# A change to a kernel

A Trainium2 kernel in raw Bass for eight cores. Each change is traced through the code before it is run; then its result is given, and at the end why.

## The inputs

From the reference program:

~~~python
kernel_name = 'mk_metaformer_d1_conv_nhwc512_r4_8652d1'
~~~

The reference program's inputs, by name, type and shape, before any split over the cores:

~~~text
x: float32 [32, 56, 56, 128]
L0_conv_w1: float32 [1, 1, 128, 64]
L0_conv_g1: float32 [64]
L0_conv_b1: float32 [64]
L0_conv_m1: float32 [64]
L0_conv_v1: float32 [64]
L0_conv_w2: float32 [3, 3, 2, 64]
L0_conv_g2: float32 [64]
L0_conv_b2: float32 [64]
L0_conv_m2: float32 [64]
L0_conv_v2: float32 [64]
L0_conv_w3: float32 [1, 1, 64, 128]
L0_conv_g3: float32 [128]
L0_conv_b3: float32 [128]
L0_conv_m3: float32 [128]
L0_conv_v3: float32 [128]
L0_ffn_Wa: float32 [3, 40, 40]
L0_ffn_ba: float32 [3, 40]
L0_ffn_Ws: float32 [3, 40, 40]
L0_ffn_bs: float32 [3, 40]
~~~

## The kernel

This version passes the check below. Parts that the changes do not touch are left out, as marked.

~~~python
from contextlib import ExitStack
import numpy as np
import concourse.bass as bass
from concourse import mybir
F32 = mybir.dt.float32
BF16 = mybir.dt.bfloat16
ALU = mybir.AluOpType
ACT = mybir.ActivationFunctionType
AX_X = mybir.AxisListType.X
P = 128
CORES = 8
BATCH_ALL, HEIGHT, WIDTH, C = 32, 56, 56, 128
BATCH = BATCH_ALL // CORES
CM = 64
HALF = CM // 2
PAIRS = BATCH // 2
NJ, NQ = 7, 8
NPAIR = (NJ + 1) // 2
NK, NO = 4, 2
RING = HEIGHT // (NK * NO)
GROUPS = PAIRS * RING
NT = NJ * P
NH = NT // NO
WPAD = 2
WROW = NJ * NQ * 2
WSLOT = WPAD + WROW
WLEN = RING * NK * WSLOT + 2 * WPAD
WIN_ROWS = (1, 2, 0, 3)
GE = 40
UNITS = 3
U0 = GE + 1
U1 = GE + 2
FW = 32
FB = UNITS * FW
NB = 3
NOUT = 6
YROWS = 32
YSTEP = 11
NIBBLE = 16
BN_EPS = 0.001
LN1_EPS, LN2_EPS = 1e-6, 1e-5
ROUND = float(2 ** 23)
BIG = float(2 ** 100)
F_NIB, F_HI, F_MID, F_LO, F_ONE, F_OFF = 0, 9, 15, 19, 21, 24
BEHIND = 5
ACT_TILES, ACT_FIRST, FIRST = 3, 2, 5
BASE_TILES, LAST_TILES, LAST = 1, 0, 4
LAST_FREE = 3
WARM = 6
KEEP_WARM = 5
STEPS = GROUPS + 12
FILLED, DRAINS = 6, 14
N_VAR = 1
N_LN = N_VAR + 4
N_RS = 3
N_FEAT = 17
F_READ = 5
N_POST = 10
K_ID, K_W16, K_IOTA, K_EPS, K_NHALF, K_PART = 0, 128, 176, 192, 206, 207
K_END = K_PART + 3
E_BN = K_END
E_W1 = E_BN + 4 * 4
EARLY = E_W1 + CM
L_V2 = 0
L_W3 = L_V2 + 2 * 3 * 2 * HALF
L_L0 = L_W3 + C
L_L1 = L_L0 + 2 * 2 * U0
L_L2 = L_L1 + 2 * UNITS * U1
LATE = L_L2 + (2 * NB - 1) * YROWS
def build(nc, x, early, late, out):
    ctx = ExitStack()
    with ctx:
        def sb(name, shape, dt=F32):
            return ctx.enter_context(nc.sbuf_tensor(name, shape, dt))
        def sem(name):
            return ctx.enter_context(nc.semaphore(name))
# ... lines 77 to 107 left out
        o_sb = sb("o_sb", [P, RING, NJ, C])
        feat = sb("feat", [P, RING, NB * FB], BF16)
        picks = sb("picks", [P, RING, NJ, 2])
        stats = sb("stats", [P, RING, 2, 2 * NPAIR, 3])
        rs_sb = sb("rs_sb", [P, RING, 4, 2 * NJ])
        std = sb("std", [P, 2 * NJ])
        inv = sb("inv", [P, 2 * NJ])
        half_sq = sb("half_sq", [P, 2 * NJ])
        near_one = sb("near_one", [P, 2 * NJ])
        veps = sb("veps", [P, RING, 2 * NJ])
        tvar = sb("tvar", [P, NJ])
        thr = sb("thr", [P, NJ])
        cen = sb("cen", [P, NJ, 2])
        yv = sb("yv", [P, NJ, 2])
        flags = sb("flags", [P, NJ, 64], BF16)
        hits = sb("hits", [P, NJ, 3 * NIBBLE], BF16)
        first_bf = sb("first_bf", [P, 3 * NIBBLE], BF16)
        best = sb("best", [P, NJ, 3])
        some = sb("some", [P, NJ, 3])
        rest = sb("rest", [P, NJ, 2])
        notadd = sb("notadd", [P, NJ])
        ft_sb = sb("ft_sb", [FB, 2, NB * P], BF16)
        h0_sb = sb("h0_sb", [UNITS * U0, 3, 4 * P])
        h1_sb = sb("h1_sb", [UNITS * U1, 5 * P])
        yt_sb = sb("yt_sb", [NB * YROWS, P])
        both = sb("both", [P, NJ, 3, 2])
        ysel = sb("ysel", [P, NJ, 3])
# ... lines 135 to 139 left out
        pt = ctx.enter_context(nc.psum_tensor("pt", [P, 1024], F32))
        p3 = ctx.enter_context(nc.psum_tensor("p3", [P, 1024], F32))
        p1 = ctx.enter_context(nc.psum_tensor("p1", [P, 512], F32))
        p2 = ctx.enter_context(nc.psum_tensor("p2", [P, 512], F32))
        ph0 = ctx.enter_context(nc.psum_tensor("ph0", [P, 512], F32))
        pm = ctx.enter_context(nc.psum_tensor("pm", [P, 512], F32))
        ph1 = pm
        pyt = p1[0:NB * YROWS, 0:P]
        py = pt[:, NT:NT + NB * YROWS]
# ... lines 149 to 156 left out
        setup_steps = sem("setup_steps")
# ... lines 158 to 161 left out
        std_ready = sem("std_ready")
        rs_steps = sem("rs_steps")
        z_ready = sem("z_ready")
        zt_psum = sem("zt_psum")
        zt_ready = sem("zt_ready")
        c1_psum = sem("c1_psum")
        win_ready = sem("win_ready")
        c2_psum = sem("c2_psum")
        h2_ready = sem("h2_ready")
        c3_psum = sem("c3_psum")
        x1_steps = sem("x1_steps")
        feat_steps = sem("feat_steps")
        ft_psum = sem("ft_psum")
        ft_ready = sem("ft_ready")
        h0_psum = sem("h0_psum")
        h0_ready = sem("h0_ready")
        h1_psum = sem("h1_psum")
        h1_ready = sem("h1_ready")
        yt_psum = sem("yt_psum")
        yt_ready = sem("yt_ready")
        y_psum = sem("y_psum")
        base_ready = sem("base_ready")
        base_act_ready = sem("base_act_ready")
        z_act_ready = sem("z_act_ready")
        post_steps = sem("post_steps")
        BN3_DIAG = 3
        CONV3_SETUP = BN3_DIAG + 1 + 2 * NO
        N_SETUP = CONV3_SETUP + 9 + UNITS + 2
        N_BN = 5
        N_CLEARED = 7
        BN_SCALE1, BN_SCALE2, BN_SCALE3 = 0, 2, 3
        def at(g, count, stage, *part):
            if 0 <= g < count:
                stage(g, *part)
        def base_tiles(g):
            return LAST_TILES if g >= GROUPS - LAST else BASE_TILES
        def act_tiles(g):
            return ACT_FIRST if 1 <= g < FIRST else ACT_TILES
        def feature_rows(g):
            return (p2 if g >= GROUPS - LAST_FREE else ph0)[0:FB, 0:NB * P // 2].bitcast(BF16)
        def layer0_bank(g, c):
            return p3[:, 512:1024] if c == 1 and g >= GROUPS - LAST_FREE else ph0
        with nc.Block() as block:
            @block.sync
            def _(sp):
                def load(g):
                    pair, v = divmod(g, RING)
                    if g >= RING:
                        sp.wait_ge(x1_steps, 2 * (g - RING + 1))
                    if g == 2:
                        sp.dma_start(late_sb[:], late).then_inc(late_loaded, 16)
                    sp.dma_start(x_sb[:, v].rearrange("p j c -> p (j c)"), x[g]).then_inc(x_loaded[v], 16)
                def copy_rows(g):
                    pair, v = divmod(g, RING)
                    sp.wait_ge(win_ready, 2 * g + 2)
                    k = NK * v
                    n = NK - 1 if v == RING - 1 else NK
                    sp.dma_start(win[CM:CM + HALF, :, WSLOT * (k + 1):WSLOT * (k + 1 + n)],
                                 win[HALF:CM, :, WSLOT * k:WSLOT * (k + n)]).then_inc(rows_copied[v], 16)
                    n = 1 if v == 0 else 0
                    sp.dma_start(win[CM + HALF:P, :, WSLOT * (k - 1 + n):WSLOT * (k + NK - 1)],
                                 win[0:HALF, :, WSLOT * (k + n):WSLOT * (k + NK)]).then_inc(rows_copied[v], 16)
                def store(g):
                    pair, v = divmod(g, RING)
                    sp.wait_ge(post_steps, N_POST * (g + 1))
                    sp.dma_start(out[g], o_sb[:, v].rearrange("p j c -> p (j c)")).then_inc(out_stored[v], 16)
                for step in range(STEPS):
                    if step < FILLED:
                        at(step, GROUPS, load)
                        at(step - 4, GROUPS, copy_rows)
                    elif step < DRAINS:
                        at(step, GROUPS, load)
                        at(step - 4, GROUPS, copy_rows)
                        at(step - 11, GROUPS, store)
                    else:
                        at(step - 4, GROUPS, copy_rows)
                        at(step - 11, GROUPS, store)
                for v in range(RING):
                    sp.wait_ge(out_stored[v], 16 * PAIRS)
            @block.tensor
            def _(pe):
                def warm_up(_):
                    for n in range(WARM):
                        nc.tensor.matmul(pm[:].rearrange("p (n c) -> p n c", c=P), ones[:], ones[:, None, :].to_broadcast([P, 4, P]),
                                         start=True, stop=True)
                def keep_warm(_):
                    nc.tensor.matmul(pm[:, 0:2 * P].rearrange("p (n c) -> p n c", c=P), ones[:], ones[:, None, :].to_broadcast([P, 2, P]),
                                     start=True, stop=True)
# ... lines 250 to 252 left out
                def spread_conv3(_):
                    pe.wait_ge(setup_steps, BN3_DIAG)
                    nc.tensor.matmul(p3[:, 0:2 * C], ones[:], diag[:], start=True, stop=True).then_inc(bn3_psum, 1)
                def transpose(g):
                    v = g % RING
                    pe.wait_ge(z_ready, g + 1)
                    pe.wait_ge(z_act_ready, g + 1)
                    if g >= 1:
                        pe.wait_ge(zt_ready, g)
                    shown = g - 8
                    if shown >= 0:
                        pe.wait_ge(post_steps, N_POST * shown + 1)
                    for j in range(NJ):
                        last = nc.tensor.transpose(pt[:, P * j:P * j + P], z_sb[:, v, j], ident)
                    last.then_inc(zt_psum, 1)
# ... lines 268 to 304 left out
                def conv3(g):
                    v = g % RING
                    pe.wait_ge(h2_ready, 2 * (g + 1))
                    if g == 0:
                        pe.wait_ge(setup_steps, CONV3_SETUP)
                    if g >= 1:
                        pe.wait_ge(x1_steps, 2 * g - 1)
                    for j in range(NJ):
                        for o in range(NO):
                            last = nc.tensor.matmul(p3[CM * o:CM * o + CM, P * j:P * j + P], h2_sb[:, j, o], w3_sb[:, o],
                                                    start=True, stop=True)
                    last.then_inc(c3_psum, 1)
                def features(g):
                    v = g % RING
                    pe.wait_ge(feat_steps, N_FEAT * (g + 1))
                    if g == 0:
                        pe.wait_ge(setup_steps, N_SETUP)
                    if g >= GROUPS - LAST_FREE:
                        pe.wait_ge(h2_ready, 2 * GROUPS)
                        pe.wait_ge(ft_ready, g)
                    elif g >= 1:
                        pe.wait_ge(h0_ready, 3 * g)
                    for b in range(NB):
                        last = nc.tensor.transpose(feature_rows(g)[:, P * b:P * b + P], feat[:, v, FB * b:FB * b + FB], ident_bf[:])
                    last.then_inc(ft_psum, 1)
                def cols(c):
                    return (0, 2 * P) if c < 2 else (2 * P, P)
                def layer0(g, c):
# ... lines 333 to 347 left out
                def layer1(g, c):
                    if c == 0 and g >= 1:
                        pe.wait_ge(h1_ready, 2 * g)
                    if c == 2:
                        pe.wait_ge(h1_ready, 2 * g + 1)
                    pe.wait_ge(h0_ready, 3 * g + c + 1)
                    lo, n = cols(c)
                    first = 2 * P if c == 1 else 0
                    for p in range(2):
                        last = nc.tensor.matmul(ph1[0:UNITS * U1, first:first + n], l1_sb[:, p], h0_sb[:, c, n * p:n * p + n],
                                                start=(p == 0), stop=(p == 1))
                    last.then_inc(h1_psum, 1)
# ... lines 360 to 372 left out
                def outputs(g):
                    v = g % RING
                    pe.wait_ge(yt_ready, g + 1)
                    if g >= 1:
                        pe.wait_ge(post_steps, N_POST * (g - 1) + 1)
                    t = min(g + 7, GROUPS - 1)
                    if t >= 0:
                        pe.wait_ge(zt_ready, t + 1)
                    nc.tensor.transpose(py, yt_sb[:], ident[0:NB * YROWS, 0:NB * YROWS]).then_inc(y_psum, 1)
# ... lines 382 to 425 left out
            def _(act):
                act.dma_start(early_sb[:], early).then_inc(early_loaded, 16)
                act.wait_ge(warm_ready, 1)
                nc.scalar.activation(warm[:], warm[:], ACT.Sqrt)
                def zt_out(g):
                    v = g % RING
                    act.wait_ge(zt_psum, g + 1)
                    if g >= RING:
                        act.wait_ge(c1_psum, g - RING + 1)
                    nc.scalar.copy(zt_sb[:, v].rearrange("p j t -> p (j t)"), pt[:, 0:NT]).then_inc(zt_ready, 1)
                def win_out(g, h):
                    v = g % RING
                    if h == 0:
                        act.wait_ge(c1_psum, g + 1)
                        if g == 0:
                            act.wait_ge(bn_folded, N_BN)
                            act.wait_ge(rings_cleared, N_CLEARED)
                        if g >= RING - 1:
                            act.wait_ge(c2_psum, g - RING + 2)
                    block = slice(CM * h, CM * h + CM)
                    dst = win[0:CM, h, WSLOT * NK * v:WSLOT * NK * (v + 1)].rearrange("p (k a) -> p k a", a=WSLOT)[:, :, WPAD:]
# ... lines 447 to 449 left out
                def h2_out(g):
                    v = g % RING
                    act.wait_ge(c2_psum, g + 1)
                    if g >= 1:
                        act.wait_ge(c3_psum, g)
                    for o in range(NO):
                        rows = slice(CM * o, CM * o + CM)
                        nc.scalar.activation(h2_sb[rows, :, o].rearrange("p j (a k) -> p j a k", k=NK),
                                             p2[rows, 0:NH].rearrange("p (k j a) -> p j a k", k=NK, j=NJ), ACT.Relu,
                                             scale=bn_scale[rows, BN_SCALE2:BN_SCALE2 + 1],
                                             bias=bn_bias[rows, BN_SCALE2:BN_SCALE2 + 1]).then_inc(h2_ready, 1)
                def normalise_act(g, part):
                    v = g % RING
                    if part == 0:
                        act.wait_ge(rs_steps, N_RS * (g + 1))
                        if g >= RING:
                            act.wait_ge(x1_steps, 2 * (g - RING + 1))
                    for j in range(1) if part == 0 else range(1, act_tiles(g)):
                        last = nc.scalar.activation(z_sb[:, v, j], x_sb[:, v, j], ACT.Identity,
                                                    scale=rs_sb[:, v, 0, j:j + 1], bias=rs_sb[:, v, 1, j:j + 1])
                    if part == 1:
                        last.then_inc(z_act_ready, 1)
                def base_act(g, part):
                    v = g % RING
                    w = (v + BEHIND) % RING
                    if part == 0:
                        act.wait_ge(rs_steps, N_RS * (g + BEHIND + 1))
                        act.wait_ge(feat_steps, N_FEAT * g + F_READ)
                    half = (base_tiles(g) + 1) // 2
                    for j in range(half) if part == 0 else range(half, base_tiles(g)):
                        nc.scalar.activation(o_sb[:, v, j], o_sb[:, v, j], ACT.Identity,
                                             scale=rs_sb[:, w, 2, NJ + j:NJ + j + 1],
                                             bias=rs_sb[:, w, 1, NJ + j:NJ + j + 1]).then_inc(base_act_ready, 1)
                def ft_out(g):
                    v = g % RING
                    act.wait_ge(ft_psum, g + 1)
                    if g >= 2:
                        act.wait_ge(h0_psum, 3 * (g - 1))
                    nc.scalar.copy(ft_sb[:, g % 2], feature_rows(g)).then_inc(ft_ready, 1)
                def h0_out(g, c):
                    v = g % RING
                    n = 4 * P if c < 2 else 2 * P
                    act.wait_ge(h0_psum, 3 * g + c + 1)
                    if g >= 1:
                        act.wait_ge(h1_psum, 3 * (g - 1) + c + 1)
                    nc.scalar.activation(h0_sb[:, c, 0:n], layer0_bank(g, c)[0:UNITS * U0, 0:n], ACT.Relu).then_inc(h0_ready, 1)
                def h1_out(g, part):
                    lo, n = ((0, 4 * P), (4 * P, P))[part]
                    act.wait_ge(h1_psum, 3 * g + 2 + part)
                    if g >= 1:
                        act.wait_ge(yt_psum, g)
                    nc.scalar.activation(h1_sb[:, lo:lo + n], ph1[0:UNITS * U1, 0:n], ACT.Relu).then_inc(h1_ready, 1)
                def yt_out(g):
                    v = g % RING
                    act.wait_ge(yt_psum, g + 1)
                    if g >= 1:
                        act.wait_ge(y_psum, g)
                    nc.scalar.copy(yt_sb[:], pyt).then_inc(yt_ready, 1)
                def roots(n):
                    w = n % RING
                    act.wait_ge(ln_steps, N_LN * n + N_VAR)
                    nc.scalar.activation(std[:], veps[:, w], ACT.Sqrt).then_inc(std_ready, 1)
                for step in range(STEPS):
# ... lines 513 to 555 left out
            def _(pool):
                nc.gpsimd.memset(ones[:], 1.0).then_inc(rings_cleared, 1)
                pads = win[:, :, WSLOT:-WSLOT - 2 * WPAD].rearrange("p h (k a) -> p h k a", a=WSLOT)[:, :, :, 0:WPAD]
                nc.gpsimd.memset(pads, 0.0).then_inc(rings_cleared, 1)
                nc.gpsimd.memset(win[:, :, 0:WSLOT], 0.0).then_inc(rings_cleared, 1)
                nc.gpsimd.memset(win[:, :, -WSLOT - 2 * WPAD:], 0.0).then_inc(rings_cleared, 1)
                nc.gpsimd.memset(feat[:], 0.0).then_inc(rings_cleared, 1)
                nc.gpsimd.memset(h2_sb[:], 0.0).then_inc(rings_cleared, 1)
                nc.gpsimd.memset(l0_sb[:], 0.0).then_inc(rings_cleared, 1)
                pool.wait_ge(early_loaded, 16)
                gain, shift, mean, var = (bn_sb[:, n] for n in range(4))
                nc.gpsimd.tensor_scalar(bn_tmp[:], var, 1.0, BN_EPS, ALU.mult, ALU.add).then_inc(bn_folded, 1)
                pool.wait_ge(bn_folded, 1)
                nc.gpsimd.tensor_tensor(bn_bias[:], bn_tmp[:], neg_half.to_broadcast([P, 4]), ALU.pow).then_inc(bn_folded, 1)
                pool.wait_ge(bn_folded, 2)
                nc.gpsimd.tensor_tensor(bn_scale[:], bn_bias[:], gain, ALU.mult).then_inc(bn_folded, 1)
                pool.wait_ge(bn_folded, 3)
                nc.gpsimd.tensor_tensor(bn_tmp[:], bn_scale[:], mean, ALU.mult).then_inc(bn_folded, 1)
                pool.wait_ge(bn_folded, 4)
                nc.gpsimd.tensor_tensor(bn_bias[:], shift, bn_tmp[:], ALU.subtract).then_inc(bn_folded, 1)
                def scales(n):
                    w = n % RING
                    pool.wait_ge(ln_steps, N_LN * (n + 1))
                    nc.gpsimd.tensor_scalar(rs_sb[:, w, 3].rearrange("p (n j) -> p n j", n=2), stats[:, w, :, 0:NJ, 1], -1.0, 1.0,
                                            ALU.mult, ALU.mult).then_inc(rs_steps, 1)
                    nc.gpsimd.tensor_scalar(rs_sb[:, w, 2], rs_sb[:, w, 0], 1.0, 1.0, ALU.mult, ALU.add).then_inc(rs_steps, 1)
                    pool.wait_ge(rs_steps, N_RS * n + 1)
                    nc.gpsimd.tensor_tensor(rs_sb[:, w, 1], rs_sb[:, w, 0], rs_sb[:, w, 3], ALU.mult).then_inc(rs_steps, 1)
                def base_pool(g, part):
                    v = g % RING
                    w = (v + BEHIND) % RING
                    if part == 0:
                        pool.wait_ge(rs_steps, N_RS * (g + BEHIND + 1))
                        pool.wait_ge(feat_steps, N_FEAT * g + F_READ)
                    first = base_tiles(g)
                    half = (first + NJ) // 2
                    for j in range(first, half) if part == 0 else range(half, NJ):
                        last = nc.gpsimd.tensor_scalar(o_sb[:, v, j], o_sb[:, v, j], rs_sb[:, w, 2, NJ + j:NJ + j + 1],
                                                       rs_sb[:, w, 1, NJ + j:NJ + j + 1], ALU.mult, ALU.add)
                    if part == 1:
                        last.then_inc(base_ready, 1)
                def normalise(g):
                    v = g % RING
                    pool.wait_ge(rs_steps, N_RS * (g + 1))
                    if g >= RING:
                        pool.wait_ge(x1_steps, 2 * (g - RING + 1))
                    pool.nop(nofuse=True)
                    for j in range(act_tiles(g), NJ):
                        last = nc.gpsimd.tensor_scalar(z_sb[:, v, j], x_sb[:, v, j], rs_sb[:, v, 0, j:j + 1],
                                                       rs_sb[:, v, 1, j:j + 1], ALU.mult, ALU.add)
                    last.then_inc(z_ready, 1)
                for step in range(STEPS):
                    if step < FILLED:
                        at(step, GROUPS + BEHIND, scales)
                        at(step, GROUPS, normalise)
                    elif step < DRAINS:
                        at(step - 8, GROUPS, base_pool, 1)
                        at(step, GROUPS + BEHIND, scales)
                        at(step, GROUPS, normalise)
                        at(step - 7, GROUPS, base_pool, 0)
                    else:
                        at(step - 8, GROUPS, base_pool, 1)
                        at(step, GROUPS + BEHIND, scales)
                        at(step - 7, GROUPS, base_pool, 0)
            @block.vector
            def _(dve):
                nc.vector.memset(warm[:], 1.0).then_inc(warm_ready, 1)
                nc.vector.memset(stats[:], 0.0).then_inc(setup_steps, 1)
                dve.wait_ge(setup_steps, 1)
                def fold_conv3(_):
                    dve.wait_ge(bn_folded, N_BN)
                    nc.vector.tensor_scalar(diag[:, 0:C], ident, bn_scale[:, BN_SCALE3:BN_SCALE3 + 1], None, ALU.mult).then_inc(setup_steps, 1)
                    nc.vector.tensor_scalar(diag[:, C:2 * C], ident, bn_bias[:, BN_SCALE3:BN_SCALE3 + 1], None, ALU.mult).then_inc(setup_steps, 1)
                def split_conv3(_):
                    k = BN3_DIAG
                    dve.wait_ge(late_loaded, 16)
                    dve.wait_ge(rings_cleared, N_CLEARED)
                    dve.wait_ge(bn3_psum, 1)
                    nc.vector.tensor_tensor(w3_sb[:], w3_raw[:, None, :].to_broadcast([P, NO, C]),
                                            p3[:, None, 0:C].to_broadcast([P, NO, C]), ALU.mult).then_inc(setup_steps, 1)
                    dve.wait_ge(setup_steps, k + 1)
                    for o in range(NO):
                        row = CM * (1 - o)
                        nc.vector.tensor_copy(w3_sb[row:row + 1, o], p3[row:row + 1, C:2 * C]).then_inc(setup_steps, 1)
                        nc.vector.memset(h2_sb[row:row + 1, :, o], 1.0).then_inc(setup_steps, 1)
                def split_layer0(_):
                    k = CONV3_SETUP
                    nc.vector.tensor_copy(ident_bf[:], ident).then_inc(setup_steps, 1)
                    nc.vector.tensor_copy(first_bf[:], first_hit).then_inc(setup_steps, 1)
                    dve.wait_ge(rings_cleared, N_CLEARED)
                    ones_cols = feat[:].rearrange("p v (t f) -> p v t f", f=FW)[:, :, 0:NJ, F_ONE:F_ONE + 3]
                    for v in range(RING):
                        last = nc.vector.memset(ones_cols[:, v], 1.0)
                    last.then_inc(setup_steps, 1)
                    part, wide, src = l0_part, l0_rest, l0_raw
                    pick = [kc[0:FB, K_PART + n:K_PART + n + 1] for n in range(3)]
                    nc.vector.tensor_copy(part[:, 0], src).then_inc(setup_steps, 1)
                    dve.wait_ge(setup_steps, k + 4)
                    nc.vector.tensor_tensor(wide[:], src, part[:, 0], ALU.subtract).then_inc(setup_steps, 1)
                    dve.wait_ge(setup_steps, k + 5)
                    nc.vector.tensor_copy(part[:, 1], wide[:]).then_inc(setup_steps, 1)
                    dve.wait_ge(setup_steps, k + 6)
                    nc.vector.tensor_tensor(part[:, 2], wide[:], part[:, 1], ALU.subtract).then_inc(setup_steps, 1)
                    dve.wait_ge(setup_steps, k + 7)
                    nc.vector.tensor_scalar(wide[:], part[:, 0], pick[0], None, ALU.mult).then_inc(setup_steps, 1)
                    dve.wait_ge(setup_steps, k + 8)
                    nc.vector.scalar_tensor_tensor(wide[:], part[:, 1], pick[1], wide[:], ALU.mult, ALU.add).then_inc(setup_steps, 1)
                    dve.wait_ge(setup_steps, k + 9)
                    to = [(FW * t, l0_sb[FW * t:FW * t + FW, 0:2, :, U0 * t:U0 * t + U0].rearrange("p a s n -> p (a s) n"), 0, 4) for t in range(UNITS)]
                    to += [(0, l0_sb[0:FW, 2, :, U0 * a:U0 * a + U0], 2 * a, 2) for a in range(2)]
                    for row, dst, first, n in to:
                        rows, cols = slice(row, row + FW), slice(U0 * first, U0 * (first + n))
                        nc.vector.scalar_tensor_tensor(dst, part[rows, 2, cols].rearrange("p (s n) -> p s n", n=U0), pick[2][rows],
                                                       wide[rows, cols].rearrange("p (s n) -> p s n", n=U0),
                                                       ALU.mult, ALU.add).then_inc(setup_steps, 1)
                def pair_of(tiles, i):
                    if 2 * i + 1 < NJ:
                        return tiles[:, 2 * i:2 * i + 2].rearrange("p t c -> p c t")
                    return tiles[:, 2 * i, :, None].to_broadcast([P, C, 2])
                def stats1(g, i):
                    pair, v = divmod(g, RING)
                    if i == 0:
                        dve.wait_ge(x_loaded[v], 16 * (pair + 1))
                    last = nc.vector.bn_stats(stats[:, v, 0, 2 * i:2 * i + 2].rearrange("p t s -> p (t s)"), pair_of(x_sb[:, v], i))
                    if i == NPAIR - 1:
                        last.then_inc(stats1_taken, 1)
                def stats2(g, i):
                    v = g % RING
                    if i == 0:
                        dve.wait_ge(x1_steps, 2 * (g + 1))
                    last = nc.vector.bn_stats(stats[:, (v + BEHIND) % RING, 1, 2 * i:2 * i + 2].rearrange("p t s -> p (t s)"),
                                              pair_of(o_sb[:, v], i))
                    if i == NPAIR - 1:
                        last.then_inc(stats2_taken, 1)
                def moments(n):
                    w = n % RING
                    if n == 0:
                        dve.wait_ge(early_loaded, 16)
                    dve.wait_ge(stats1_taken, min(n, GROUPS - 1) + 1)
                    if n >= BEHIND:
                        dve.wait_ge(stats2_taken, n - BEHIND + 1)
                    if n >= RING:
                        dve.wait_ge(z_ready, n - RING + 1)
                        dve.wait_ge(z_act_ready, n - RING + 1)
                    nc.vector.scalar_tensor_tensor(veps[:, w].rearrange("p (n j) -> p n j", n=2), stats[:, w, :, 0:NJ, 2], 1.0 / C,
                                                   eps.rearrange("p (n j) -> p n j", n=2), ALU.mult, ALU.add).then_inc(ln_steps, 1)
                def inverse(n, part):
                    w = n % RING
# ... lines 704 to 707 left out
                    elif part == 1:
                        dve.wait_ge(ln_steps, k + 1)
                        nc.vector.scalar_tensor_tensor(half_sq[:], inv[:], -0.5, inv[:], ALU.mult, ALU.mult).then_inc(ln_steps, 1)
                    elif part == 2:
                        dve.wait_ge(ln_steps, k + 2)
                        nc.vector.tensor_tensor(near_one[:], half_sq[:], veps[:, w], ALU.mult).then_inc(ln_steps, 1)
                    else:
                        dve.wait_ge(ln_steps, k + 3)
                        old = n - RING - BEHIND
                        if old >= 0:
                            dve.wait_ge(base_ready, old + 1)
                            dve.wait_ge(base_act_ready, sum(base_tiles(n) for n in range(old + 1)))
                        nc.vector.scalar_tensor_tensor(rs_sb[:, w, 0], near_one[:], 1.5, inv[:], ALU.add, ALU.mult).then_inc(ln_steps, 1)
                def residual(g, part):
                    pair, v = divmod(g, RING)
                    z = z_sb[:, v].rearrange("p j c -> p (j c)")
                    if part == 0:
                        dve.wait_ge(c3_psum, g + 1)
                        nc.vector.tensor_tensor(z, p3[:, 0:NT], z, ALU.add).then_inc(x1_steps, 1)
                    else:
                        dve.wait_ge(x1_steps, 2 * g + 1)
                        if g >= RING:
                            dve.wait_ge(out_stored[v], 16 * pair)
                        nc.vector.scalar_tensor_tensor(o_sb[:, v].rearrange("p j c -> p (j c)"), z, 0.0, x_sb[:, v].rearrange("p j c -> p (j c)"),
                                                       ALU.max, ALU.add).then_inc(x1_steps, 1)
                def features(g, part):
                    v = g % RING
                    w = (v + BEHIND) % RING
                    k = N_FEAT * g
                    f = feat[:, v].rearrange("p (t f) -> p t f", f=FW)[:, 0:NJ]
                    m = picks[:, v]
                    def spread(ap, n):
                        return ap[:, :, :, None].to_broadcast([P, NJ, ap.shape[2], n])
                    def each(ap, n):
                        return ap[:, :, None].to_broadcast([P, NJ, n])
                    if part == 0:
                        dve.wait_ge(ln_steps, N_LN * (g + BEHIND + 1))
                        nc.vector.tensor_tensor(tvar[:], veps[:, w, NJ:], rs_sb[:, w, 0, NJ:], ALU.mult).then_inc(feat_steps, 1)
                        dve.wait_ge(rs_steps, N_RS * (g + BEHIND + 1))
                        nc.vector.tensor_tensor(cen[:], o_sb[:, v, :, 45:47], each(rs_sb[:, w, 3, NJ:], 2), ALU.add).then_inc(feat_steps, 1)
                    elif part == 1:
                        dve.wait_ge(feat_steps, k + 1)
                        nc.vector.scalar_tensor_tensor(thr[:], tvar[:], 0.5, stats[:, w, 1, 0:NJ, 1], ALU.mult, ALU.add).then_inc(feat_steps, 1)
                        dve.wait_ge(feat_steps, k + 2)
                        nc.vector.tensor_tensor(yv[:], cen[:], each(rs_sb[:, w, 0, NJ:], 2), ALU.mult).then_inc(feat_steps, 1)
                    elif part == 2:
                        dve.wait_ge(feat_steps, k + 3)
                        nc.vector.scalar_tensor_tensor(flags[:], o_sb[:, v, :, 0:64], 1.0, each(thr[:], 64),
                                                       ALU.mult, ALU.is_gt).then_inc(feat_steps, 1)
                        dve.wait_ge(feat_steps, k + 4)
                        if g >= RING:
                            dve.wait_ge(ft_psum, g - RING + 1)
                        nc.vector.tensor_copy(f[:, :, F_HI:F_MID].rearrange("p t (a n) -> p t a n", n=3), spread(yv[:], 3)).then_inc(feat_steps, 1)
                    elif part == 3:
                        if g == 0:
                            dve.wait_ge(setup_steps, N_SETUP)
                        dve.wait_ge(feat_steps, k + 5)
                        nc.vector.tensor_tensor(hits[:], flags[:, :, NIBBLE:64], first_bf[:, None, :].to_broadcast([P, NJ, 3 * NIBBLE]),
                                                ALU.mult).then_inc(feat_steps, 1)
                        dve.wait_ge(feat_steps, k + 6)
                        nc.vector.tensor_tensor(rest[:], yv[:], f[:, :, F_HI:F_MID:3], ALU.subtract).then_inc(feat_steps, 1)
                        if g >= RING:
                            dve.wait_ge(post_steps, N_POST * (g - RING + 1))
                        nc.vector.tensor_tensor(m[:, :, 0], flags[:, :, 0], flags[:, :, 1], ALU.mult).then_inc(feat_steps, 1)
                    elif part == 4:
                        dve.wait_ge(feat_steps, k + 7)
                        nc.vector.tensor_reduce(best[:], hits[:].rearrange("p t (a n) -> p t a n", n=NIBBLE), AX_X, ALU.min).then_inc(feat_steps, 1)
                        dve.wait_ge(feat_steps, k + 8)
                        nc.vector.tensor_copy(f[:, :, F_MID:F_LO].rearrange("p t (a n) -> p t a n", n=2), spread(rest[:], 2)).then_inc(feat_steps, 1)
                        dve.wait_ge(feat_steps, k + 9)
                        nc.vector.tensor_tensor(notadd[:], flags[:, :, 0], m[:, :, 0], ALU.subtract).then_inc(feat_steps, 1)
                    elif part == 5:
                        dve.wait_ge(feat_steps, k + 10)
                        nc.vector.tensor_scalar(some[:], best[:], 0.0, None, ALU.is_lt).then_inc(feat_steps, 1)
                        dve.wait_ge(feat_steps, k + 11)
                        nc.vector.tensor_tensor(f[:, :, F_LO:F_ONE], rest[:], f[:, :, F_MID:F_LO:2], ALU.subtract).then_inc(feat_steps, 1)
                        dve.wait_ge(feat_steps, k + 12)
                        nc.vector.tensor_tensor(m[:, :, 1], notadd[:], flags[:, :, 2], ALU.mult).then_inc(feat_steps, 1)
                    else:
                        dve.wait_ge(feat_steps, k + 13)
                        nc.vector.scalar_tensor_tensor(f[:, :, F_NIB:F_HI].rearrange("p t (a n) -> p t a n", n=3), spread(best[:], 3), float(NIBBLE),
                                                       spread(some[:], 3), ALU.add, ALU.mult).then_inc(feat_steps, 1)
                        dve.wait_ge(feat_steps, k + 15)
                        nc.vector.tensor_scalar(f[:, :, F_OFF:F_OFF + 2], m, -1.0, 1.0, ALU.mult, ALU.add).then_inc(feat_steps, 1)
                def post(g, part):
                    v = g % RING
                    k = N_POST * g
                    m = picks[:, v]
                    if part == 0:
                        dve.wait_ge(y_psum, g + 1)
                        nc.vector.tensor_tensor(both[:], py[:, 0:NJ * YSTEP].rearrange("p (t n) -> p t n", n=YSTEP)[:, :, 0:NOUT].rearrange("p t (a s) -> p t a s", s=2),
                                                      m[:, :, None, :].to_broadcast([P, NJ, 3, 2]), ALU.mult).then_inc(post_steps, 1)
                        nc.vector.tensor_tensor(active[:], m[:, :, 0], m[:, :, 1], ALU.add).then_inc(post_steps, 1)
                    elif part == 1:
                        dve.wait_ge(post_steps, k + 1)
                        nc.vector.tensor_tensor(ysel[:], both[:, :, :, 0], both[:, :, :, 1], ALU.add).then_inc(post_steps, 1)
                    elif part == 2:
                        dve.wait_ge(post_steps, k + 3)
                        nc.vector.tensor_scalar(yclip[:], ysel[:], 0.0, float(NIBBLE - 1), ALU.max, ALU.min).then_inc(post_steps, 1)
                    elif part == 3:
                        dve.wait_ge(post_steps, k + 4)
                        nc.vector.tensor_scalar(yround[:], yclip[:, :, 0:2], ROUND, ROUND, ALU.add, ALU.subtract).then_inc(post_steps, 1)
                    elif part == 4:
                        dve.wait_ge(post_steps, k + 5)
                        nc.vector.scalar_tensor_tensor(target[:], yround[:], 1.0, active[:, :, None].to_broadcast([P, NJ, 2]),
                                                             ALU.add, ALU.mult).then_inc(post_steps, 1)
                    elif part == 5:
                        dve.wait_ge(post_steps, k + 6)
                        nc.vector.tensor_tensor(hot[:], iota1[:, None, None, :].to_broadcast([P, NJ, 2, NIBBLE]),
                                                      target[:, :, :, None].to_broadcast([P, NJ, 2, NIBBLE]), ALU.is_equal).then_inc(post_steps, 1)
                    elif part in (6, 7):
                        n, lo = ((0, 32), (1, 36))[part - 6]
                        dve.wait_ge(post_steps, k + part + 1)
                        if part == 6:
                            dve.wait_ge(base_ready, g + 1)
                            dve.wait_ge(base_act_ready, sum(base_tiles(n) for n in range(g + 1)))
                        o = o_sb[:, v, :, lo:lo + NIBBLE]
                        nc.vector.scalar_tensor_tensor(o, hot[:, :, n], 2.0, o, ALU.mult, ALU.add).then_inc(post_steps, 1)
                    else:
                        dve.wait_ge(post_steps, k + 9)
                        o = o_sb[:, v, :, 40]
                        nc.vector.scalar_tensor_tensor(o, yclip[:, :, 2], 0.5, o, ALU.is_gt, ALU.add).then_inc(post_steps, 1)
                for step in range(STEPS):
                    if step < FILLED:
# ... lines 832 to 909 left out
def _constants():
    k = np.zeros((P, K_END), np.float32)
    k[:, K_ID:K_ID + P] = np.eye(P)
    k[:, K_W16:K_W16 + 48] = np.tile(np.arange(-16, 0), 3)
    k[:, K_IOTA:K_IOTA + 16] = np.arange(1, 17)
    k[:, K_EPS:K_EPS + NJ] = LN1_EPS
    k[:, K_EPS + NJ:K_EPS + 2 * NJ] = LN2_EPS
    k[:, K_NHALF] = -0.5
    for row, part in _feature_parts():
        for t in range(UNITS):
            k[FW * t + row, K_PART + part] = 1.0
    return k
def _feature_parts():
    rows = [(F_NIB + 3 * a + n, n) for a in range(3) for n in range(3)]
    rows += [(F_HI + 3 * a + n, n) for a in range(2) for n in range(3)]
    rows += [(F_MID + 2 * a + n, n) for a in range(2) for n in range(2)]
    rows += [(F_LO + a, 0) for a in range(2)]
    rows += [(F_ONE + n, n) for n in range(3)]
    rows += [(F_OFF + a, 0) for a in range(2)]
    return rows
# ... lines 930 to 947 left out
def _place(inputs):
# ... lines 949 to 951 left out
    for n, part in enumerate("gbmv"):
        p1, p2, p3 = f[part + "1"], f[part + "2"], f[part + "3"]
        bn[:, n, 0] = np.tile(p1[:HALF], 4)
        bn[:, n, 1] = np.tile(p1[HALF:], 4)
        bn[:, n, 2] = np.tile(p2, 2)
# ... lines 957 to 965 left out
    l0 = np.tile(_layer0(W, bias).transpose(2, 0, 1, 3), (UNITS, 1, 1, 1))
# ... lines 967 to 973 left out
        def head(t, m, row, which):
            l2[t, :GE, m, row] = W[p][2][which]
            l2[t, GE + p, m, row] = bias[p][2][which]
# ... lines 977 to 990 left out
    for first, part in ((0, _constants()), (E_BN, bn), (E_W1, f["w1"].reshape(C, CM))):
        early[:, first:first + part.size // P] = part.reshape(P, -1)
    w3 = np.tile(f["w3"].reshape(CM, C), (NO, 1))
    for first, rows, part in ((L_V2, P, v2), (L_W3, P, w3), (L_L0, FB, l0), (L_L1, UNITS * U0, l1), (L_L2, UNITS * U1, l2)):
        late[:rows, first:first + part.size // rows] = part.reshape(rows, -1)
    return {"early": early, "late": late}
IMAGE_DIMS = (PAIRS, 2, RING, NK, NO, NJ, NQ, C)
GROUP_ORDER = (0, 2, 4, 6, 1, 3, 5, 7)
def _to_groups(images):
    return np.ascontiguousarray(images.reshape(IMAGE_DIMS).transpose(GROUP_ORDER)).reshape(GROUPS, P, NT)
def _from_groups(groups):
    dims = [IMAGE_DIMS[d] for d in GROUP_ORDER]
    return groups.reshape(dims).transpose(np.argsort(GROUP_ORDER)).reshape(BATCH, HEIGHT, WIDTH, C)
def kernel(**inputs):
    import concourse.bacc as bacc
    from concourse.bass_utils import run_bass_kernel_spmd as run
    nc = bacc.Bacc("TRN2", target_bir_lowering=False, num_devices=CORES)
    weights = {f"{n}_dram": a for n, a in _place({n: a for n, a in inputs.items() if n != "x"}).items()}
    x = np.asarray(inputs["x"]).reshape(CORES, BATCH, HEIGHT, WIDTH, C)
    per_core = [{"x_dram": _to_groups(x[core]), **weights} for core in range(CORES)]
    args = [nc.dram_tensor(n, a.shape, mybir.dt.from_np(a.dtype), kind="ExternalInput").ap() for n, a in per_core[0].items()]
    args.append(nc.dram_tensor("out_dram", (GROUPS, P, NT), F32, kind="ExternalOutput").ap())
    build(nc, *args)
    results = run(nc, per_core, core_ids=list(range(CORES))).results
    return np.concatenate([_from_groups(r["out_dram"]) for r in results], axis=0)
~~~

## The check

Each version is built for the chip and then run in the instruction-level simulator with its race detector on. The run must end, and the outputs must be finite and agree with the reference within bounds. A version can fail by a data race, a semaphore race, a deadlock, NaN or inf, wrong values, a read of memory that it has not written, or a refusal by the build. The simulator fills memory that was never written with NaN and refuses most reads of bytes that still belong to an earlier tile. The race detector takes semaphore waits and drains, with what follows from them, as order. Queue order serves between TensorE's matmuls and transposes, except in the row-tile case below; on another engine it does not order a compute instruction's write after an earlier compute instruction's read, whatever the distance. It also counts as data races, when nothing orders them, two engines on one PSUM bank and 32-partition quadrant, reads included; two matmuls from different row tiles of one tiling mode into one bank and quadrant; and two Pool instructions in which different Q7 cores both read or both write the same 16 partitions, the cores being counted from each operand's start partition. A wait on an engine's compute instruction covers its earlier compute instructions. Most reads of SBUF or PSUM bytes last written under another tensor's name are refused, padding included.

## Change 1, to the kernel above

~~~diff
--- before.py
+++ after.py
@@ -46,6 +46,7 @@
 ACT_TILES, ACT_FIRST, FIRST = 3, 2, 5
 BASE_TILES, LAST_TILES, LAST = 1, 0, 4
 LAST_FREE = 3
+FLAG_RING = 2
 WARM = 6
 KEEP_WARM = 5
 STEPS = GROUPS + 12
@@ -53,8 +54,9 @@
 N_VAR = 1
 N_LN = N_VAR + 4
 N_RS = 3
-N_FEAT = 17
-F_READ = 5
+N_FEAT = 7
+F_FLAGS = 3
+N_SPARE = 10
 N_POST = 10
 K_ID, K_W16, K_IOTA, K_EPS, K_NHALF, K_PART = 0, 128, 176, 192, 206, 207
 K_END = K_PART + 3
@@ -119,7 +121,7 @@
         thr = sb("thr", [P, NJ])
         cen = sb("cen", [P, NJ, 2])
         yv = sb("yv", [P, NJ, 2])
-        flags = sb("flags", [P, NJ, 64], BF16)
+        flags = sb("flags", [P, FLAG_RING, NJ, 64], BF16)
         hits = sb("hits", [P, NJ, 3 * NIBBLE], BF16)
         first_bf = sb("first_bf", [P, 3 * NIBBLE], BF16)
         best = sb("best", [P, NJ, 3])
@@ -171,6 +173,7 @@
         c3_psum = sem("c3_psum")
         x1_steps = sem("x1_steps")
         feat_steps = sem("feat_steps")
+        spare_steps = sem("spare_steps")
         ft_psum = sem("ft_psum")
         ft_ready = sem("ft_ready")
         h0_psum = sem("h0_psum")
@@ -317,6 +320,7 @@
                 def features(g):
                     v = g % RING
                     pe.wait_ge(feat_steps, N_FEAT * (g + 1))
+                    pe.wait_ge(spare_steps, N_SPARE * (g + 1))
                     if g == 0:
                         pe.wait_ge(setup_steps, N_SETUP)
                     if g >= GROUPS - LAST_FREE:
@@ -474,7 +478,8 @@
                     w = (v + BEHIND) % RING
                     if part == 0:
                         act.wait_ge(rs_steps, N_RS * (g + BEHIND + 1))
-                        act.wait_ge(feat_steps, N_FEAT * g + F_READ)
+                        act.wait_ge(feat_steps, N_FEAT * g + F_FLAGS)
+                        act.wait_ge(spare_steps, N_SPARE * g + 1)
                     half = (base_tiles(g) + 1) // 2
                     for j in range(half) if part == 0 else range(half, base_tiles(g)):
                         nc.scalar.activation(o_sb[:, v, j], o_sb[:, v, j], ACT.Identity,
@@ -586,7 +591,8 @@
                     w = (v + BEHIND) % RING
                     if part == 0:
                         pool.wait_ge(rs_steps, N_RS * (g + BEHIND + 1))
-                        pool.wait_ge(feat_steps, N_FEAT * g + F_READ)
+                        pool.wait_ge(feat_steps, N_FEAT * g + F_FLAGS)
+                        pool.wait_ge(spare_steps, N_SPARE * g + 1)
                     first = base_tiles(g)
                     half = (first + NJ) // 2
                     for j in range(first, half) if part == 0 else range(half, NJ):
@@ -594,6 +600,45 @@
                                                        rs_sb[:, w, 1, NJ + j:NJ + j + 1], ALU.mult, ALU.add)
                     if part == 1:
                         last.then_inc(base_ready, 1)
+                def spares(g, part):
+                    v = g % RING
+                    w = (v + BEHIND) % RING
+                    k = N_SPARE * g
+                    f = feat[:, v].rearrange("p (t f) -> p t f", f=FW)[:, 0:NJ]
+                    m = picks[:, v]
+                    flag = flags[:, g % FLAG_RING]
+                    def spread(ap, n):
+                        return ap[:, :, :, None].to_broadcast([P, NJ, ap.shape[2], n])
+                    def each(ap, n):
+                        return ap[:, :, None].to_broadcast([P, NJ, n])
+                    if part == 0:
+                        pool.wait_ge(rs_steps, N_RS * (g + BEHIND + 1))
+                        nc.gpsimd.tensor_tensor(cen[:], o_sb[:, v, :, 45:47], each(rs_sb[:, w, 3, NJ:], 2), ALU.add).then_inc(spare_steps, 1)
+                        pool.wait_ge(spare_steps, k + 1)
+                        nc.gpsimd.tensor_tensor(yv[:], cen[:], each(rs_sb[:, w, 0, NJ:], 2), ALU.mult).then_inc(spare_steps, 1)
+                        pool.wait_ge(spare_steps, k + 2)
+                        if g >= RING:
+                            pool.wait_ge(ft_psum, g - RING + 1)
+                        if g == 0:
+                            pool.wait_ge(setup_steps, N_SETUP)
+                        nc.gpsimd.tensor_copy(f[:, :, F_HI:F_MID].rearrange("p t (a n) -> p t a n", n=3), spread(yv[:], 3)).then_inc(spare_steps, 1)
+                        pool.wait_ge(spare_steps, k + 3)
+                        nc.gpsimd.tensor_tensor(rest[:], yv[:], f[:, :, F_HI:F_MID:3], ALU.subtract).then_inc(spare_steps, 1)
+                        pool.wait_ge(spare_steps, k + 4)
+                        nc.gpsimd.tensor_copy(f[:, :, F_MID:F_LO].rearrange("p t (a n) -> p t a n", n=2), spread(rest[:], 2)).then_inc(spare_steps, 1)
+                        pool.wait_ge(spare_steps, k + 5)
+                        nc.gpsimd.tensor_tensor(f[:, :, F_LO:F_ONE], rest[:], f[:, :, F_MID:F_LO:2], ALU.subtract).then_inc(spare_steps, 1)
+                    else:
+                        pool.wait_ge(feat_steps, N_FEAT * g + F_FLAGS)
+                        if g >= RING:
+                            pool.wait_ge(post_steps, N_POST * (g - RING + 1))
+                        nc.gpsimd.tensor_tensor(m[:, :, 0], flag[:, :, 0], flag[:, :, 1], ALU.mult).then_inc(spare_steps, 1)
+                        pool.wait_ge(spare_steps, k + 7)
+                        nc.gpsimd.tensor_tensor(notadd[:], flag[:, :, 0], m[:, :, 0], ALU.subtract).then_inc(spare_steps, 1)
+                        pool.wait_ge(spare_steps, k + 8)
+                        nc.gpsimd.tensor_tensor(m[:, :, 1], notadd[:], flag[:, :, 2], ALU.mult).then_inc(spare_steps, 1)
+                        pool.wait_ge(spare_steps, k + 9)
+                        nc.gpsimd.tensor_scalar(f[:, :, F_OFF:F_OFF + 2], m, -1.0, 1.0, ALU.mult, ALU.add).then_inc(spare_steps, 1)
                 def normalise(g):
                     v = g % RING
                     pool.wait_ge(rs_steps, N_RS * (g + 1))
@@ -609,14 +654,18 @@
                         at(step, GROUPS + BEHIND, scales)
                         at(step, GROUPS, normalise)
                     elif step < DRAINS:
-                        at(step - 8, GROUPS, base_pool, 1)
                         at(step, GROUPS + BEHIND, scales)
                         at(step, GROUPS, normalise)
+                        at(step - 5, GROUPS, spares, 0)
+                        at(step - 6, GROUPS, spares, 1)
                         at(step - 7, GROUPS, base_pool, 0)
+                        at(step - 7, GROUPS, base_pool, 1)
                     else:
-                        at(step - 8, GROUPS, base_pool, 1)
                         at(step, GROUPS + BEHIND, scales)
+                        at(step - 5, GROUPS, spares, 0)
+                        at(step - 6, GROUPS, spares, 1)
                         at(step - 7, GROUPS, base_pool, 0)
+                        at(step - 7, GROUPS, base_pool, 1)
             @block.vector
             def _(dve):
                 nc.vector.memset(warm[:], 1.0).then_inc(warm_ready, 1)
@@ -735,7 +784,6 @@
                     w = (v + BEHIND) % RING
                     k = N_FEAT * g
                     f = feat[:, v].rearrange("p (t f) -> p t f", f=FW)[:, 0:NJ]
-                    m = picks[:, v]
                     def spread(ap, n):
                         return ap[:, :, :, None].to_broadcast([P, NJ, ap.shape[2], n])
                     def each(ap, n):
@@ -743,52 +791,33 @@
                     if part == 0:
                         dve.wait_ge(ln_steps, N_LN * (g + BEHIND + 1))
                         nc.vector.tensor_tensor(tvar[:], veps[:, w, NJ:], rs_sb[:, w, 0, NJ:], ALU.mult).then_inc(feat_steps, 1)
-                        dve.wait_ge(rs_steps, N_RS * (g + BEHIND + 1))
-                        nc.vector.tensor_tensor(cen[:], o_sb[:, v, :, 45:47], each(rs_sb[:, w, 3, NJ:], 2), ALU.add).then_inc(feat_steps, 1)
                     elif part == 1:
                         dve.wait_ge(feat_steps, k + 1)
                         nc.vector.scalar_tensor_tensor(thr[:], tvar[:], 0.5, stats[:, w, 1, 0:NJ, 1], ALU.mult, ALU.add).then_inc(feat_steps, 1)
+                    elif part == 2:
+                        if g >= FLAG_RING:
+                            dve.wait_ge(spare_steps, N_SPARE * (g - FLAG_RING + 1))
                         dve.wait_ge(feat_steps, k + 2)
-                        nc.vector.tensor_tensor(yv[:], cen[:], each(rs_sb[:, w, 0, NJ:], 2), ALU.mult).then_inc(feat_steps, 1)
-                    elif part == 2:
-                        dve.wait_ge(feat_steps, k + 3)
-                        nc.vector.scalar_tensor_tensor(flags[:], o_sb[:, v, :, 0:64], 1.0, each(thr[:], 64),
+                        nc.vector.scalar_tensor_tensor(flags[:, g % FLAG_RING], o_sb[:, v, :, 0:64], 1.0, each(thr[:], 64),
                                                        ALU.mult, ALU.is_gt).then_inc(feat_steps, 1)
-                        dve.wait_ge(feat_steps, k + 4)
-                        if g >= RING:
-                            dve.wait_ge(ft_psum, g - RING + 1)
-                        nc.vector.tensor_copy(f[:, :, F_HI:F_MID].rearrange("p t (a n) -> p t a n", n=3), spread(yv[:], 3)).then_inc(feat_steps, 1)
                     elif part == 3:
                         if g == 0:
                             dve.wait_ge(setup_steps, N_SETUP)
+                        dve.wait_ge(feat_steps, k + 3)
+                        nc.vector.tensor_tensor(hits[:], flags[:, g % FLAG_RING, :, NIBBLE:64], first_bf[:, None, :].to_broadcast([P, NJ, 3 * NIBBLE]),
+                                                ALU.mult).then_inc(feat_steps, 1)
+                    elif part == 4:
+                        dve.wait_ge(feat_steps, k + 4)
+                        nc.vector.tensor_reduce(best[:], hits[:].rearrange("p t (a n) -> p t a n", n=NIBBLE), AX_X, ALU.min).then_inc(feat_steps, 1)
+                    elif part == 5:
                         dve.wait_ge(feat_steps, k + 5)
-                        nc.vector.tensor_tensor(hits[:], flags[:, :, NIBBLE:64], first_bf[:, None, :].to_broadcast([P, NJ, 3 * NIBBLE]),
-                                                ALU.mult).then_inc(feat_steps, 1)
+                        nc.vector.tensor_scalar(some[:], best[:], 0.0, None, ALU.is_lt).then_inc(feat_steps, 1)
+                    else:
+                        if g >= RING:
+                            dve.wait_ge(ft_psum, g - RING + 1)
                         dve.wait_ge(feat_steps, k + 6)
-                        nc.vector.tensor_tensor(rest[:], yv[:], f[:, :, F_HI:F_MID:3], ALU.subtract).then_inc(feat_steps, 1)
-                        if g >= RING:
-                            dve.wait_ge(post_steps, N_POST * (g - RING + 1))
-                        nc.vector.tensor_tensor(m[:, :, 0], flags[:, :, 0], flags[:, :, 1], ALU.mult).then_inc(feat_steps, 1)
-                    elif part == 4:
-                        dve.wait_ge(feat_steps, k + 7)
-                        nc.vector.tensor_reduce(best[:], hits[:].rearrange("p t (a n) -> p t a n", n=NIBBLE), AX_X, ALU.min).then_inc(feat_steps, 1)
-                        dve.wait_ge(feat_steps, k + 8)
-                        nc.vector.tensor_copy(f[:, :, F_MID:F_LO].rearrange("p t (a n) -> p t a n", n=2), spread(rest[:], 2)).then_inc(feat_steps, 1)
-                        dve.wait_ge(feat_steps, k + 9)
-                        nc.vector.tensor_tensor(notadd[:], flags[:, :, 0], m[:, :, 0], ALU.subtract).then_inc(feat_steps, 1)
-                    elif part == 5:
-                        dve.wait_ge(feat_steps, k + 10)
-                        nc.vector.tensor_scalar(some[:], best[:], 0.0, None, ALU.is_lt).then_inc(feat_steps, 1)
-                        dve.wait_ge(feat_steps, k + 11)
-                        nc.vector.tensor_tensor(f[:, :, F_LO:F_ONE], rest[:], f[:, :, F_MID:F_LO:2], ALU.subtract).then_inc(feat_steps, 1)
-                        dve.wait_ge(feat_steps, k + 12)
-                        nc.vector.tensor_tensor(m[:, :, 1], notadd[:], flags[:, :, 2], ALU.mult).then_inc(feat_steps, 1)
-                    else:
-                        dve.wait_ge(feat_steps, k + 13)
                         nc.vector.scalar_tensor_tensor(f[:, :, F_NIB:F_HI].rearrange("p t (a n) -> p t a n", n=3), spread(best[:], 3), float(NIBBLE),
                                                        spread(some[:], 3), ALU.add, ALU.mult).then_inc(feat_steps, 1)
-                        dve.wait_ge(feat_steps, k + 15)
-                        nc.vector.tensor_scalar(f[:, :, F_OFF:F_OFF + 2], m, -1.0, 1.0, ALU.mult, ALU.add).then_inc(feat_steps, 1)
                 def post(g, part):
                     v = g % RING
                     k = N_POST * g
~~~

### Trace

1. Hunks in order.
- Constants: `FLAG_RING = 2`; `N_FEAT` 17 to 7; `F_READ = 5` replaced by `F_FLAGS = 3`; new `N_SPARE = 10`.
- `flags` gains a leading free dimension of 2.
- New semaphore `spare_steps`.
- PE `features` adds a wait on `spare_steps` of 10(g+1).
- ACT `base_act` and Pool `base_pool` wait on `feat_steps` 7g+3 and `spare_steps` 10g+1.
- New Pool stage `spares(g, part)`: writes `cen`, `yv`, `rest`, `notadd`, `picks`, and the `feat` columns F_HI, F_MID, F_LO, F_OFF.
- Pool loop: `spares` calls in the two later branches; `base_pool` part 1 moves to directly after part 0.
- DVE `features`: the moved operations go, and the waits are renumbered.

2. Sizes. RING = 56 // 8 = 7, PAIRS = 2, GROUPS = 14, STEPS = 26. `flags` grows by 7 × 64 × 2 = 896 bytes per partition. That growth is small, so no sum is needed.

3. DVE count per group. tvar 1, thr 2, flags 3, hits 4, best 5, some 6, F_NIB write 7. This equals `N_FEAT = 7`, and `F_FLAGS = 3` is reached by the flags instruction. The waits k+1 to k+6 each name the preceding result. The WAR cases hold as well: `best` of group g+1 is written after `wait_ge(feat_steps, k + 4)`, whose value cannot be reached before the F_NIB reader of group g has incremented to 7(g+1). The same arithmetic closes `thr` (written after k+1) and `hits` (written after k+3).

4. Pool count per group. Part 0: cen 1, yv 2, F_HI copy 3, rest 4, F_MID copy 5, F_LO 6. Part 1: m0 7, notadd 8, m1 9, F_OFF 10. The total is 10, as `N_SPARE` says. These numbers assume that spares(g, 0) and spares(g, 1) both finish before spares(g+1, 0) begins.

5. Operand legality on Pool. All operands are SBUF: `o_sb`, `rs_sb`, `feat`, `flags`, `picks`, `cen`, `yv`, `rest`, `notadd`. None is PSUM, which the Trainium skill's PSUM page bars to GpSimd. Every operand starts at partition 0 over 128 partitions, so each Q7 core keeps to its own 16 partitions. Nothing here is refused on the printed lines.

6. Question: is the Pool schedule consistent with the count in step 4? The first branch is `if step < FILLED`, with FILLED = 6, so it covers steps 0 to 5. It holds only `scales` and `normalise`. The first `spares` call is therefore in the second branch at step 6.
- Step 6: `at(step - 5, GROUPS, spares, 0)` gives spares(1, 0), then `at(step - 6, GROUPS, spares, 1)` gives spares(0, 1).
- spares(0, 0) would need step 5, which lies in the branch without it. It is never issued.

7. First Pool trip through `spares`, at step 6 with g = 1: k = 10, v = 1, w = 6. The opening wait is `pool.wait_ge(rs_steps, N_RS * (g + BEHIND + 1))`, which is 3 × 7 = 21. `at(step, GROUPS + BEHIND, scales)` at step 6 is scales(6), which brings `rs_steps` to 3 × 7 = 21 once `ln_steps` reaches 35. The wait can be met without later Pool work. The cen instruction then runs, and `spare_steps` goes from 0 to 1.

8. Next line: `pool.wait_ge(spare_steps, k + 1)`, a wait for 11. Every increment of `spare_steps` in the diff is on a Pool instruction inside `spares`. The semaphore is new, so the unchanged left-out lines cannot increment it. The value is 1, and Pool executes its stream in order, so the later `spares` calls sit behind this wait. Nothing can bring 1 to 11. Pool stops here for ever.

9. Question: would the missing group 0 alone explain this, so that another reading of step 5 saves it? Suppose spares(0, 0) had run and left 6. Then spares(1, 0) comes before spares(0, 1) in the same step; its cen makes the value 7, and the wait is still for 11. The inversion of the two calls blocks independently of the branch boundary. A middle trip has the same pattern, spares(s−5, 0) ahead of spares(s−6, 1), and so does the third branch; neither is reached.

10. Consequence on the other engines. PE `features(0)` waits for `spare_steps` 10 and never gets it. DVE flags for g = 2 waits for `N_SPARE * (2 - FLAG_RING + 1)` = 10, a value never reached. ACT base_act(0, 0) waits for only 1, which the cen of group 1 happens to supply. SP waits in store(0) for `post_steps` 10, and no post stage can pass without the features. All engines end blocked.

11. Question: could a race or a bad read be reported before the stop? The cen of group 1 reads `o_sb[:, 1]` and `rs_sb[:, 6, 3]`.
- The first was written by residual(1, 1), which stats2(1) follows through `x1_steps`. moments(6) waits `stats2_taken` of 2, and Pool's scales(6) waits on `ln_steps` behind it, which carries the order to Pool.
- The second was written by scales(6), and the wait for 21 covers its completion across Q7 cores.
- Only Pool touches `cen`.

12. The early release in step 10 needs its own look. If base_act(0, 0) is issued, it rewrites `o_sb[:, 0, 0]` only once `feat_steps` is at least 3, so the flags read of group 0 is complete. The intended cen read of group 0 never takes place, so no unordered pair arises. stats2(0) reads the same tile, but it precedes `rs_steps` 18 through `stats2_taken`. This closes on the printed lines.

13. Semaphore race: all `spare_steps` increments belong to Pool instructions and only one is ever made before the stop. No competing increment exists. The `flags` slots for groups 0 and 1 are distinct, and the DVE writes before the stop have no Pool reader to conflict with, since no `spares` part 1 is issued before it.

14. Weighing. One fault is certain on every schedule: Pool waits for `spare_steps` 11 at value 1, with the only increments behind that wait. It is met at Pool step 6. The omitted F_HI, F_MID and F_LO columns of group 0 would give wrong values, but PE never gets that far. The forecast is a deadlock.

Verdict before the run: it deadlocks (chance of passing: 2 in 100).

### Result

The version deadlocked.

~~~text
DeadlockException: Deadlock detected!
simulate(): machine quiescent with 33 timeline(s) still parked — deadlock:
  core 0 I-1466: parked on SemWait { wait: SyncWait { sync_type: semaphore, id: 144, ant_name: Some("ft_psum"), wait_mode: sem_ge_imm, wait_value: Some(1), wait_reg: None }, receive_overhead_ns: 8 }
  core 0 I-2067: parked on SemWait { wait: SyncWait { sync_type: semaphore, id: 143, ant_name: Some("spare_steps"), wait_mode: sem_ge_imm, wait_value: Some(11), wait_reg: None }, receive_overhead_ns: 35 }
[cut]
~~~

## Trying a fix

Steps 6, 8 and 9 found it: I-2067 is the Pool wait on `spare_steps` for 11, the `k + 1` of `spares(1, 0)`, at value 1. The ft_psum wait of I-1466 follows from it. Both parts of one group must be issued together, from group 0.

~~~diff
--- before.py
+++ after.py
@@ -657,5 +657,5 @@
                         at(step, GROUPS + BEHIND, scales)
                         at(step, GROUPS, normalise)
-                        at(step - 5, GROUPS, spares, 0)
+                        at(step - 6, GROUPS, spares, 0)
                         at(step - 6, GROUPS, spares, 1)
                         at(step - 7, GROUPS, base_pool, 0)
@@ -663,5 +663,5 @@
                     else:
                         at(step, GROUPS + BEHIND, scales)
-                        at(step - 5, GROUPS, spares, 0)
+                        at(step - 6, GROUPS, spares, 0)
                         at(step - 6, GROUPS, spares, 1)
                         at(step - 7, GROUPS, base_pool, 0)
~~~

Step 6 now issues group 0 and step 19 group 13, so each group runs counts 10g+1 to 10g+10. The failed run passed `scales(6)` and `normalise(6)` with no group 0 increment, so moving part 0 behind them forms no cycle there. The slot waits cover `flags`, `picks`, `feat` and `rs_sb`. The risk is a cycle through left-out DVE, ACT or PE schedules, above all `setup_steps` and the flags wait, now met first. Chance of passing: 82 in 100.

The patched version passed the check.

The run confirms the cure: with the deadlock gone, no second fault shows. It was not run on a chip. "Both parts of one group must be issued together" is too strong: part 1 need only precede the next group's part 0. Part 0 gives up its chance to run before `scales(g + 6)`. Both parts at `step - 5`, from the first branch on, would keep the count too, but Pool would then wait for the flags of group g before `normalise(g + 6)`; whether that blocks rests on left-out DVE, ACT and PE schedules (not run). Neither hunk ran alone.

## Why change 1 failed

The rule is in the code: absolute wait counts presuppose group order. Before the change the moved operations were counted on `feat_steps` inside DVE's `features`, whose step loop is left out and likely kept that order. A chip would hang too (not run): the Trainium skill's hang page lists unsatisfiable semaphore waits as a cause.

The trace in hindsight. The forecast was right, by the true cause. Steps 6 to 8 decided it, and step 9 correctly separates the inverted order from the missing group 0.

Step 10 has a false claim: "SP waits in store(0) for `post_steps` 10". At step 11 `copy_rows(7)` comes before store(0) and needs `win_ready` 16; group 7 needs `z_ready` 8, but Pool stops in step 6 after normalise(6), at 7. SP therefore never reaches store(0). Part of that chain lies in left-out lines, as do the step loops that decide whether PE and DVE stop exactly where step 10 says.

The result settles the deadlock. The wrong values of step 14 are never met; the patched version issues spares(0, 0) and has no such gap.

To carry over. When stages move to another engine's stream and wait on absolute counts k + n of one semaphore, list the calls in the order the step loop issues them, across its branches, and check that group 0 is issued and that each group's parts finish counting before the next group's begin.
